# A change to a kernel

A Trainium2 kernel in raw Bass. Each change is traced through the code before it is run; then its result is given, and at the end why.

## The inputs

The reference program's inputs, by name, type and shape:

~~~text
x: float32 [4, 128, 64, 160]
L0_conv_w1: float32 [128, 128]
L0_conv_b1: float32 [128]
L0_conv_g1: float32 [128]
L0_conv_be1: float32 [128]
L0_conv_m1: float32 [128]
L0_conv_v1: float32 [128]
L0_conv_off_w: float32 [27, 256, 3, 3]
L0_conv_off_b: float32 [27]
L0_conv_dcn_w: float32 [128, 128, 3, 3]
L0_conv_dcn_b: float32 [128]
L0_conv_g2: float32 [128]
L0_conv_be2: float32 [128]
L0_conv_m2: float32 [128]
L0_conv_v2: float32 [128]
L1_conv_kernel_td: float32 [128, 1, 9, 128]
L1_conv_kernel_dt: float32 [128, 1, 9, 128]
L1_conv_kernel_lr: float32 [128, 1, 9, 128]
L1_conv_kernel_rl: float32 [128, 1, 9, 128]
~~~

## The kernel

This version passes the check below. Parts that the changes do not touch are left out, as marked.

~~~python
from contextlib import ExitStack
import numpy as np
import concourse.bass as bass
from concourse import mybir
F32 = mybir.dt.float32
F32R = mybir.dt.float32r
I32 = mybir.dt.int32
U32 = mybir.dt.uint32
ALU = mybir.AluOpType
ACT = mybir.ActivationFunctionType
B, C, H, W = 4, 128, 64, 160
WP = W + 2
P = 128
PIX = H * WP
TILES = PIX // P
GROUPS = TILES // 3
GW = 3 * P
TAPS = 9
TG = 24
FLIP = TG * 512
FEAT = (H + 2) * WP + 2
# ... lines 22 to 25 left out
CH = 27
BR = 4
BANDS = H // BR
SH, SW = H + 8, W + 8
XR = 8
FREE = 1
# ... lines 32 to 34 left out
def shape_constants():
    c = np.zeros((P, N_CONST), np.float32)
    at = 0
# ... lines 38 to 53 left out
def build(nc, x, consts, params, w1t, offw, offb, dcnw, sweepw, out):
# ... lines 55 to 63 left out
    with ExitStack() as ctx:
        def sb(name, shape, dt=F32):
            return ctx.enter_context(nc.sbuf_tensor(name, shape, dt))
        def sem(name):
            return ctx.enter_context(nc.semaphore(name))
# ... lines 69 to 75 left out
        at = 0
# ... lines 77 to 86 left out
        select = cst[0:96, at:at + 3 * CH].rearrange("p (a o) -> p a o", a=3)
        inv1, inv2, c1, c2 = (bn[:, k:k + 1] for k in (2, 3, 4, 5))
        stat = sb("stat", [P, 2 * BANDS, 6])
        mv = sb("mv", [P, 2])
        dev = sb("dev", [P, 4])
        norm = sb("norm", [P, 2, 2])
        SHARED = 5920
        arena = sb("arena", [P, FLIP + FEAT + SHARED])
        def carve(start):
            at = [start]
            def part(n):
                a = arena[:, at[0]:at[0] + n]
                at[0] += n
                assert at[0] <= FLIP + FEAT + SHARED
                return a
            return part
        part = carve(0)
        flip = part(FLIP)
        feat = part(FEAT)
        raw = part(4 * BR * WP).rearrange("p (s r w) -> p s r w", s=4, w=WP)
        fband = part(2 * BR * W).rearrange("p (s r w) -> p s r w", s=2, w=W)
        stage = part(2 * 512).rearrange("p (s n) -> p s n", s=2)
        tband = part(2 * 512).rearrange("p (s t c) -> p s t c", s=2, c=C)
        part = carve(FLIP + FEAT)
        ysb = part(GW + 2)
        off = part(CH * 27).rearrange("p (t o) -> p t o", o=27)
        pyx = part(CH * 18)
        fl_f = part(CH * 18)
        gt = part(CH * 18)
        mask = part(CH * 9)
        wa = part(CH * 9)
        wb = part(CH * 9)
        wout = part(CH * 36)
        ridx = part(CH * 9)
# ... lines 121 to 135 stand in the diff
        res = sb("res", [P, 3, 2, P])
        pre = sb("pre", [P, 3, P])
        mid = sb("mid", [P, 3, P])
        samp = sb("samp", [P, 3, 3, P])
        def bank(name, shape):
            return ctx.enter_context(nc.psum_tensor(name, shape, F32))
        pt = [bank(f"pt{u}", [P, 512]) for u in range(3)]
# ... lines 143 to 149 stand in the diff
        raw_in = [sem(f"raw_in{s}") for s in range(4)]
        raw_used = sem("raw_used")
        raw_saved = [sem(f"raw_saved{s}") for s in range(4)]
        stat_step = sem("stat_step")
        avg_mm = sem("avg_mm")
        std_done = sem("std_done")
        norm_ready = sem("norm_ready")
        flip_zero = sem("flip_zero")
        edges_zero = sem("edges_zero")
# ... lines 159 to 184 left out
        blended = sem("blended")
        pt_mm = sem("pt_mm")
        samp_ready = sem("samp_ready")
        acc_mm = sem("acc_mm")
        pre_ready = sem("pre_ready")
        pre_sum = sem("pre_sum")
# ... lines 191 to 208 stand in the diff
        V_STEPS, H_STEPS = H - 1, W - 1
        NXR = H // XR
        LAST = B * GROUPS
        def before(g, j):
            return (g, j - 1) if j else (g - 1, 2)
        def program(e, loop):
            def group(g, items=(), first=False, hooks=((), (), ())):
                for j in range(3):
                    if j < len(items):
                        items[j]()
                    if j == 2 and len(items) == 4:
                        items[3]()
                    e.tile(g, j, first and j == 0, first, hooks[j])
            def prepare_alone(b):
                e.begin(b)
                with loop(0, 2) as i:
# ... lines 225 to 227 left out
                with loop(0, 4) as i:
# ... lines 229 to 231 left out
                with loop(0, TG // 2) as i:
                    e.table_rows(b, i)
                e.offsets_begin(b)
                for c in range(3):
                    with loop(0, 9) as i:
# ... lines 237 to 239 left out
            def prepare_between(b, g0):
                e.begin(b)
                for i in range(2):
                    group(g0 + i, [lambda q=q: e.statistics(b, i, q) for q in range(4)], first=(g0 + i == 0))
                e.image_norm(b)
                with loop(0, 4) as i:
                    group(i + (g0 + 2), [lambda q=q: e.band(b, i, q) for q in range(2)])
                e.save_feat(b)
                with loop(0, 3) as i:
                    group(i + (g0 + 6), [lambda q=q: e.table_rows(b, 4 * i + q) for q in range(4)])
                e.offsets_begin(b)
                for c in range(3):
                    if (g0 + 9 + 3 * c) % GROUPS == 0:
                        e.gate((g0 + 9 + 3 * c) // GROUPS)
                    with loop(0, 3) as i:
                        group(i + (g0 + 9 + 3 * c), [lambda q=q: e.offsets(b, c, 3 * i + q) for q in range(3)])
                    if c:
# ... lines 257 to 268 stand in the diff
            for b in range(1, B):
                prepare_between(b, 18 * (b - 1))
                e.save_weights(b, 2)
            e.gate(2)
            e.gate(3)
            group(54)
            e.sweep_load(0)
            group(55)
            e.sweep_begin(0)
# ... lines 278 to 299 stand in the diff
            e.sweep_load(1)
# ... lines 301 to 317 stand in the diff
            return [9 * i // n for i in range(n)]
        class Idle:
            def nothing(self, *a):
                pass
            start = end = begin = statistics = image_norm = band = save_feat = table_rows = offsets = offsets_begin = nothing
            weights = save_weights = gate = tile = last_tile = sweep_load = sweep_begin = sweep_weights = nothing
            row_step = turn_corner = col_step = sweep_end = nothing
        def row_count(p, sweep, t):
            return t + (2 * p + sweep) * V_STEPS
        def col_count(p, sweep, t):
            return t + (2 * p + sweep - 2) * H_STEPS
        def row_at(sweep, t):
            return bass.ds(t + 5, 1) if sweep == 0 else bass.ds(t * -1 + (4 + H - 2), 1)
        def col_at(sweep, t):
            return bass.ds(t + 5, 1) if sweep == 2 else bass.ds(t * -1 + (4 + W - 2), 1)
        block = ctx.enter_context(nc.Block())
        @block.sync
        def _(sp):
            class Loads(Idle):
                def start(self):
                    for count in (feat_done, tband_ready, y_ready, off_done, sel_mm):
                        sp.sem_inc(count, FREE)
                    for count in (*raw_saved, *tband_saved, *out_saved, *mid_saved):
                        sp.sem_inc(count, 16 * FREE)
                    sp.dma_start(cst[:], consts).then_inc(const_in, 16)
                    sp.dma_start(prm[:], params).then_inc(const_in, 16)
                    sp.dma_start(w1_sb[:], w1t).then_inc(const_in, 16)
                    sp.dma_start(offw_sb[:], offw).then_inc(const_in, 16)
                    sp.dma_start(offb_sb[:], offb.partition_broadcast(P)).then_inc(const_in, 16)
                    sp.dma_start(dcn_sb[:], dcnw).then_inc(const_in, 16)
                    sp.wait_ge(zeroed, 1)
                    for corner, back in enumerate(BACKS):
                        for lo, hi in ((0, FRONT - back), (NTR - back, NTR)):
                            for r in range(lo, hi, P):
                                n = min(P, hi - r)
                                for rows, row0 in table_of:
                                    sp.dma_start(rows[row0 + r:row0 + r + n, corner * C:(corner + 1) * C],
                                                 tband[0:n, 0, 0]).then_inc(edge_saved, 16)
                def gate(self, b):
                    sp.wait_ge(wout_saved, 48 * (b + 1))
                    sp.wait_ge(iout_saved, 48 * (b + 1))
                    sp.wait_ge(feat_saved, 16 * (b + 1))
                    for s in range(4):
                        sp.wait_ge(raw_saved[s], 64 * (b + 1) + 16 * FREE)
                def store_mid(self, g, j):
                    sp.wait_ge(mid_ready, 3 * g + (j + 1))
                    sp.dma_start(mid_pos[:, bass.ds(g * GW + j * P, P)], mid[:, j, :]).then_inc(mid_saved[j], 16)
                def tile(self, g, j, first, first_group, hooks):
                    if not first_group:
                        sp.wait_ge(blended, 81 * g + 27 * (j - 2))
                    sp.dma_start(wts[:, j], wts_d[:, bass.ds(g * 108 + j * 36, 36)].rearrange("p (k c) -> p k c", c=4)).then_inc(wts_in[j], 16)
                    if not first_group:
                        sp.wait_ge(fetched[j], 144 * g)
                    sp.dma_start(idx[:, j], idx_d[:, bass.ds(g * 27 + j * 9, 9)]).then_inc(idx_in[j], 16)
                    if not first_group:
                        self.store_mid(g - 1, j)
                    sp.dma_start(res[:, j, 0, :], feat_pos[:, bass.ds(g * GW + j * P, P)]).then_inc(res_in[j], 16)
                    sp.dma_start(res[:, j, 1, :], x_pos[:, bass.ds(g * GW + j * P, P)]).then_inc(res_in[j], 16)
                def last_tile(self):
# ... lines 377 to 387 stand in the diff
                                sp.wait_ge(out_saved[s], 16 * i + 16 * ((NXR // 2) * (2 * p + im) + FREE))
                                sp.dma_start(xres[:, s], mid_img[:, 2 * p + im, bass.ds((2 * i + s) * XR, XR), 0:W]).then_inc(xres_in[s], 16)
                def end(self):
                    for s in range(2):
                        sp.wait_ge(out_saved[s], 16 * ((NXR // 2) * B + FREE))
            program(Loads(), sp.Fori)
        @block.gpsimd
        def _(pool):
            class Gathers(Idle):
                def start(self):
                    pool.memset(flip, 0.0).then_inc(flip_zero, 1)
                def gate(self, b):
# ... lines 400 to 402 left out
                    for s in range(2):
                        pool.wait_ge(tband_saved[s], 64 * (TG // 2) * (b + 1) + 16 * FREE)
                def tile(self, g, j, first, first_group, hooks):
                    pool.wait_ge(idx_in[j], 16 * g + 16)
                    if not first_group:
                        pool.wait_ge(pt_mm, 9 * g + (3 * j - 6))
                    pool.sem_inc(fetch_begun, 1)
                    for k in range(TAPS):
# ... lines 411 to 415 left out
        def _(pe):
# ... lines 417 to 421 left out
            def turn(g, j, u, first):
# ... lines 423 to 425 left out
                for k in range(3):
                    mm = pe.transpose(pt[u][:, k * P:(k + 1) * P], corners[:, j, 3 * u + k, 0:C], ident)
                mm.then_inc(pt_mm, 1)
            def product(g, j, u):
# ... lines 430 to 432 left out
                for k in range(3):
                    mm = pe.matmul(pacc[:, 0:P], dcn_sb[:, 3 * u + k, :], samp[:, u, k, :],
                                   start=(u == 0 and k == 0), stop=(u == 2 and k == 2))
                mm.then_inc(acc_mm, 1)
            class Products(Idle):
                def start(self):
                    pe.wait_ge(const_in, 96)
                def image_norm(self, b):
                    pe.wait_ge(off_done, GROUPS * b + FREE)
# ... lines 442 to 444 left out
                def band(self, b, i, q):
                    for s in range(2):
                        n = 4 * i + (BANDS * b + 2 * q + s)
                        pe.wait_ge(f_ready, n + 1)
                        pe.wait_ge(feat_done, n + FREE)
                        for h, ps in enumerate((pa, pb)):
                            mm = pe.matmul(ps[:, 0:2 * W], w1_sb[:], fband[:, s, 2 * h:2 * h + 2, :], start=True, stop=True)
                        mm.then_inc(feat_mm, 1)
                def save_feat(self, b):
                    pe.wait_ge(feat_done, BANDS * (b + 1) + FREE)
                def table_rows(self, b, m):
                    for s, ps in enumerate((pa, pb)):
                        pe.wait_ge(staged, 2 * m + (TG * b + s + 1))
                        pe.wait_ge(tband_ready, 2 * m + (TG * b + s + FREE - 1) if b else 2 * m + (s + FREE))
                        for t in range(4):
                            mm = pe.transpose(ps[:, t * P:(t + 1) * P], stage[:, s, t * P:(t + 1) * P], ident)
                        mm.then_inc(turned, 1)
                def offsets_begin(self, b):
                    pe.wait_ge(tband_ready, TG * (b + 1) + FREE)
                def offsets(self, b, c, i):
                    n = i + (GROUPS * b + 9 * c)
                    pe.wait_ge(y_ready, n + FREE)
                    for k in range(6):
                        src = (flip, feat)[k // 3]
                        mm = pe.matmul(pa[0:96, 0:GW + 2], offw_sb[:, k, :], src[:, bass.ds(i * GW + (9 * c * GW + (k % 3) * WP), GW + 2)],
                                       start=(k == 0), stop=(k == 5))
                    mm.then_inc(conv_mm, 1)
                    pe.wait_ge(y_ready, n + (1 + FREE))
                    pe.wait_ge(off_done, n + FREE)
                    for t in range(3):
                        for kx in range(3):
                            mm = pe.matmul(pb[:, t * CH:(t + 1) * CH], ysb[0:96, t * P + kx:t * P + kx + P], select[:, kx, :],
                                           start=(kx == 0), stop=(kx == 2))
                    mm.then_inc(sel_mm, 1)
                def tile(self, g, j, first, first_group, hooks):
                    lag = [] if first else [
                        (-0.5, lambda: turn(*before(g, j), 2, first_group and j == 1)),
                        (0.5, lambda: product(*before(g, j), 1)),
                        (1.5, lambda: product(*before(g, j), 2))]
# ... lines 484 to 490 stand in the diff
                def last_tile(self):
                    turn(LAST - 1, 2, 2, False)
                    product(LAST - 1, 2, 1)
                    product(LAST - 1, 2, 2)
                def sweep_begin(self, p):
                    pe.wait_ge(off_done, GROUPS * B + FREE)
# ... lines 497 to 524 stand in the diff
        def _(act):
            def root(n):
                act.wait_ge(stat_step, 5 * n + 4)
                act.activation(dev[:, 3:4], dev[:, 2:3], ACT.Sqrt).then_inc(std_done, 1)
            def scale_corner(g, j, u):
                if u == 0:
                    act.wait_ge(wts_in[j], 16 * g + 16)
                    act.wait_ge(fetched[j], 144 * g + 144)
                for k in range(3 * u, 3 * u + 3):
                    op = act.activation(corners[:, j, k, 0:C], corners[:, j, k, 0:C], ACT.Copy, scale=wts[:, j, k, 0:1])
                op.then_inc(scaled, 1)
            def keep_samples(g, j, u, first):
                act.wait_ge(pt_mm, 9 * g + (3 * j + u + 1))
                if not first:
                    act.wait_ge(acc_mm, 9 * g + (3 * j + u - 2))
                act.copy(samp[:, u].rearrange("p k n -> p (k n)"), pt[u][:, 0:3 * P]).then_inc(samp_ready, 1)
            def normalize(g, j, first_group):
                act.wait_ge(acc_mm, 9 * g + (3 * j + 3))
                if not first_group:
                    act.wait_ge(mid_ready, 3 * g + (j - 2))
                act.activation(pre[:, j], pacc[:, 0:P], ACT.Identity, bias=c2, scale=inv2).then_inc(pre_ready, 1)
            class Activations(Idle):
# ... lines 547 to 555 left out
                def load(self, b, at, q, second):
                    if second:
                        for s in range(2):
                            act.wait_ge(raw_saved[2 * q + s], 16 * at + 16 * (4 * b + FREE))
                    else:
                        act.wait_ge(raw_used, 4 * at + (16 * b + 2 * q + 1))
                    for s in range(2):
                        rows = bass.ds(at * 16 + (8 * q + 4 * s), BR)
                        act.dma_start(raw[:, 2 * q + s, :, 0:W], x[b, :, rows, :]).then_inc(raw_in[2 * q + s], 16)
# ... lines 565 to 601 left out
                def save_feat(self, b):
                    act.wait_ge(feat_done, BANDS * (b + 1) + FREE)
                    act.dma_start(feat_pos[:, b * PIX:(b + 1) * PIX], feat[:, WP + 1:WP + 1 + PIX]).then_inc(feat_saved, 16)
                    for s in range(2):
                        act.wait_ge(tband_saved[s], 64 * (TG // 2) * b + 16 * FREE)
                def table_rows(self, b, m):
                    for s, ps in enumerate((pa, pb)):
                        act.wait_ge(turned, 2 * m + (TG * b + s + 3))
                        act.wait_ge(tband_saved[s], 64 * m + (64 * (TG // 2) * b + 16 * FREE))
                        act.copy(tband[:, s].rearrange("p t c -> p (t c)"), ps[:, 0:512]).then_inc(tband_ready, 1)
                    for s in range(2):
                        act.wait_ge(tband_ready, 2 * m + (TG * b + s + 1 + FREE))
                        for corner, back in enumerate(BACKS):
                            table, row0 = table_of[b]
                            rows = table[bass.ds(m * 1024 + (row0 + FRONT - back + 512 * s), 512), corner * C:(corner + 1) * C]
                            act.dma_start(rows.rearrange("(t p) c -> p t c", p=P), tband[:, s]).then_inc(tband_saved[s], 16)
                def offsets(self, b, c, i):
                    n = i + (GROUPS * b + 9 * c)
                    act.wait_ge(conv_mm, n + 1)
                    act.wait_ge(sel_mm, n + FREE)
                    act.copy(ysb[0:96, :], pa[0:96, 0:GW + 2]).then_inc(y_ready, 1)
                def offsets_begin(self, b):
                    for s in range(2):
                        act.wait_ge(tband_saved[s], 64 * (TG // 2) * (b + 1) + 16 * FREE)
                    for s in range(4):
                        act.wait_ge(raw_saved[s], 64 * (b + 1) + 16 * FREE)
                def weights(self, b, c):
                    act.wait_ge(off_done, GROUPS * b + 9 * (c + 1) + FREE)
                    act.wait_ge(calc, 14 * (3 * b + c))
                    act.activation(mask.rearrange("p (t k) -> p t k", k=9), off[:, :, 18:27], ACT.Sigmoid).then_inc(mask_ready, 1)
                def save_weights(self, b, c):
                    act.wait_ge(wout_ready, 2 * (3 * b + c + 1))
                    t0 = b * TILES + c * CH
# ... lines 635 to 649 stand in the diff
                def sweep_load(self, p):
                    act.wait_ge(pads_zero, 1)
                    if p:
                        act.wait_ge(out_ready, 2 * NXR)
                    for j in range(3):
                        act.wait_ge(mid_saved[j], 16 * (2 * GROUPS * (p + 1) + FREE))
                    for im in range(2):
                        act.dma_start(state[:, im, 4:4 + H, 4:4 + W], mid_img[:, 2 * p + im, :, 0:W]).then_inc(state_in[im], 16)
                def sweep_begin(self, p):
                    for im in range(2):
                        root(B + 2 * p + im)
                        act.wait_ge(norm_ready, B + 2 * p + im + 1)
# ... lines 662 to 667 stand in the diff
                            for s in range(2):
                                act.wait_ge(out_ready, 2 * i + (NXR * (2 * p + im) + s + 1))
                                act.dma_start(out[2 * p + im, :, bass.ds((2 * i + s) * XR, XR), :], xres[:, s]).then_inc(out_saved[s], 16)
            program(Activations(), act.Fori)
        @block.vector
        def _(dve):
            def group_norm(n, im):
# ... lines 675 to 678 left out
                dve.tensor_tensor(dev[:, 0:1], mv[:, 0:1], pa[:, 0:1], ALU.subtract).then_inc(stat_step, 1)
                dve.wait_ge(stat_step, s0 + 2)
                dve.scalar_tensor_tensor(out=dev[:, 1:2], in0=dev[:, 0:1], scalar=dev[:, 0:1], in1=mv[:, 1:2],
                                         op0=ALU.mult, op1=ALU.add).then_inc(stat_step, 1)
                dve.wait_ge(avg_mm, 2 * n + 2)
                dve.tensor_scalar(dev[:, 2:3], pa[:, 1:2], EPS, None, ALU.add).then_inc(stat_step, 1)
# ... lines 685 to 687 left out
                dve.scalar_tensor_tensor(out=norm[:, im, 1:2], in0=pa[:, 0:1], scalar=-1.0, in1=norm[:, im, 0:1],
                                         op0=ALU.mult, op1=ALU.mult).then_inc(norm_ready, 1)
            def rows_and_weights(b, c):
# ... lines 691 to 697 left out
                link(dve.tensor_tensor(pyx.rearrange("p (t k v) -> p t k v", t=CH, v=2),
                                       off[:, :, 0:18].rearrange("p t (k v) -> p t k v", v=2),
                                       yx_of[:, c * CH:(c + 1) * CH, :].unsqueeze(2).to_broadcast([P, CH, TAPS, 2]), ALU.add))
# ... lines 701 to 714 left out
                dve.tensor_scalar(iout[:], ridx, float(table_of[b][1] + FRONT + WP + 1), None, ALU.add).then_inc(wout_ready, 1)
# ... lines 716 to 723 left out
                dve.tensor_tensor(wq[:, :, 0], wb, wq[:, :, 1], ALU.subtract).then_inc(wout_ready, 1)
                dve.wait_ge(wout_ready, 2 * (n + 1))
                dve.sem_inc(calc, 1)
            def finish_tile(g, j):
                dve.wait_ge(pre_ready, 3 * g + (j + 1))
                dve.wait_ge(res_in[j], 32 * g + 32)
                dve.tensor_tensor(pre[:, j], pre[:, j], res[:, j, 0], ALU.add).then_inc(pre_sum, 1)
                dve.wait_ge(pre_sum, 3 * g + (j + 1))
                dve.wait_ge(mid_saved[j], 16 * g + 16 * FREE)
                dve.scalar_tensor_tensor(out=mid[:, j], in0=pre[:, j], scalar=0.0, in1=res[:, j, 1],
                                         op0=ALU.max, op1=ALU.add).then_inc(mid_ready, 1)
            def blend(g, j, u, c):
                for k in range(3):
# ... lines 737 to 739 left out
                    dve.scalar_tensor_tensor(out=tap[:, 0:C], in0=tap[:, c * C:(c + 1) * C],
                                             scalar=wts[:, j, 3 * u + k, c:c + 1], in1=tap[:, 0:C],
                                             op0=ALU.mult, op1=ALU.add).then_inc(blended, 1)
            class Vectors(Idle):
                def start(self):
                    dve.memset(arena[:, FLIP + FEAT:FLIP + FEAT + SHARED], 0.0).then_inc(zeroed, 1)
                    dve.sem_inc(raw_used, 3)
                    dve.sem_inc(flipped, 2)
                    dve.sem_inc(turned, 2)
                    dve.wait_ge(const_in, 96)
                    pr = prm[:].rearrange("p (l v) -> p l v", v=5)
                    dve.tensor_scalar(bn[:, 0:2], pr[:, :, 4], EPS, None, ALU.add).then_inc(bn_step, 1)
                    dve.wait_ge(bn_step, 2)
                    dve.reciprocal(bn[:, 0:2], bn[:, 6:8]).then_inc(bn_step, 1)
                    dve.wait_ge(bn_step, 3)
                    dve.tensor_tensor(bn[:, 2:4], bn[:, 0:2], pr[:, :, 1], ALU.mult)
                    dve.tensor_tensor(bn[:, 6:8], pr[:, :, 0], pr[:, :, 3], ALU.subtract).then_inc(bn_step, 1)
                    dve.wait_ge(bn_step, 4)
                    for l in range(2):
                        op = dve.scalar_tensor_tensor(out=bn[:, 4 + l:5 + l], in0=bn[:, 6 + l:7 + l], scalar=bn[:, 2 + l:3 + l],
# ... lines 760 to 767 stand in the diff
                        for h in range(2):
                            op = dve.bn_stats(stat[:, bass.ds(16 * i + (4 * q + 2 * s + h), 1), :].rearrange("p a s -> p (a s)"),
                                              raw[:, 2 * (q % 2) + s, 2 * h:2 * h + 2, 0:W])
                        op.then_inc(raw_used, 1)
                def image_norm(self, b):
                    dve.wait_ge(raw_used, 16 * (b + 1) + 3)
# ... lines 774 to 778 left out
                def band(self, b, i, q):
                    for s in range(2):
                        dve.wait_ge(f_ready, 4 * i + (BANDS * b + 2 * q + s + 1))
                        rows = flip[:, bass.ds((i * 16 + (8 * q + 4 * s + 1)) * WP, BR * WP)].rearrange("p (r w) -> p r w", w=WP)
                        dve.tensor_copy(rows[:, :, 1:1 + W], fband[:, s, :, ::-1]).then_inc(flipped, 1)
# ... lines 784 to 789 left out
                def offsets(self, b, c, i):
                    dve.wait_ge(sel_mm, i + (GROUPS * b + 9 * c + 1 + FREE))
                    dve.tensor_tensor(off[:, bass.ds(3 * i, 3), :], pb[:, 0:3 * CH].rearrange("p (t o) -> p t o", t=3),
                                      offb_sb[:].unsqueeze(1).to_broadcast([P, 3, CH]), ALU.add).then_inc(off_done, 1)
                def offsets_begin(self, b):
                    for s in range(2):
                        dve.wait_ge(tband_saved[s], 64 * (TG // 2) * (b + 1) + 16 * FREE)
                    for s in range(4):
                        dve.wait_ge(raw_saved[s], 64 * (b + 1) + 16 * FREE)
                    dve.wait_ge(feat_mm, BANDS * (b + 1))
                    dve.wait_ge(turned, TG * (b + 1) + 2)
                def weights(self, b, c):
                    dve.wait_ge(off_done, GROUPS * b + 9 * (c + 1) + FREE)
                    rows_and_weights(b, c)
                def tile(self, g, j, first, first_group, hooks):
                    spots = hook_spots(len(hooks))
                    for phase in range(9):
                        u, c = phase // 3, phase % 3 + 1
                        for i, spot in enumerate(spots):
                            if spot == phase:
                                hooks[i]()
# ... lines 811 to 813 left out
                    if not first:
                        finish_tile(*before(g, j))
                def last_tile(self):
                    finish_tile(LAST - 1, 2)
                def sweep_load(self, p):
                    if p == 0:
# ... lines 820 to 826 stand in the diff
                            for cols in (slice(0, 4), slice(4 + W, SW)):
                                op = dve.memset(state[:, im, 4:4 + H, cols], 0.0)
                        op.then_inc(pads_zero, 1)
                def sweep_begin(self, p):
                    for im in range(2):
                        dve.wait_ge(state_in[im], 16 * (p + 1))
                        with dve.Fori(0, H // 2) as i:
                            dve.bn_stats(stat[:, bass.ds(i, 1), :].rearrange("p a s -> p (a s)"),
                                         state[:, im, bass.ds(2 * i + 4, 2), 4:4 + W]).then_inc(state_stats, 1)
                        dve.wait_ge(state_stats, (H // 2) * (2 * p + im + 1))
                        group_norm(B + 2 * p + im, im)
                    inner = state[:, 1, 4:4 + H, 4:4 + W]
                    dve.wait_ge(norm_ready, B + 2 * p + 2)
# ... lines 840 to 894 stand in the diff
                                dve.wait_ge(xres_in[s], 16 * i + 16 * ((NXR // 2) * (2 * p + im) + 1))
                                dve.tensor_tensor(xres[:, s], xres[:, s], state[:, im, bass.ds((2 * i + s) * XR + 4, XR), 4:4 + W],
                                                  ALU.add).then_inc(out_ready, 1)
            program(Vectors(), dve.Fori)
def kernel(x, L0_conv_w1, L0_conv_b1, L0_conv_g1, L0_conv_be1, L0_conv_m1, L0_conv_v1, L0_conv_off_w, L0_conv_off_b,
# ... lines 900 to 903 left out
    offw = np.zeros((C, 2, 3, 3, 32), np.float32)
    offw[..., :CH] = np.asarray(L0_conv_off_w).reshape(CH, 2, C, 3, 3).transpose(2, 1, 3, 4, 0)
    arrays = {
# ... lines 907 to 912 left out
        "offw": offw.reshape(C, 6, 96),
        "offb": np.asarray(L0_conv_off_b),
        "dcnw": np.asarray(L0_conv_dcn_w).reshape(C, C, TAPS).transpose(1, 2, 0),
        "sweepw": np.stack([np.asarray(a)[:, 0].transpose(2, 1, 0) for a in (
# ... lines 917 to 924 left out
    args.append(nc.dram_tensor("out_0", (B, C, H, W), F32, kind="ExternalOutput").ap())
# ... lines 926 to 928 left out
~~~

## The check

Each version is built for the chip and then run in the instruction-level simulator with its race detector on. The run must end, and the outputs must be finite and agree with the reference within bounds. A version can fail by a data race, a semaphore race, a deadlock, NaN or inf, wrong values, a read of memory that it has not written, or a refusal by the build. The simulator fills memory that was never written with NaN and refuses most reads of bytes that still belong to an earlier tile.

## Change 1, to the kernel above

~~~diff
--- before.py
+++ after.py
@@ -121,15 +121,16 @@
         part = carve(0)
         state = part(2 * SH * SW).rearrange("p (b h w) -> p b h w", b=2, w=SW)
         wstage = part(TAPS * C)
-        xres = part(2 * XR * W).rearrange("p (s r w) -> p s r w", s=2, w=W)
+        xres_flat = part(2 * XR * W)
+        xres = xres_flat.rearrange("p (s r w) -> p s r w", s=2, w=W)
         fl_i = sb("fl_i", [P, CH * 18], I32)
         iout = sb("iout", [P, CH * 9], U32)
+        wcol = (wstage, xres_flat[:, 0:TAPS * C])
         sw_hi = sb("sw_hi", [P, TAPS, C], F32R)
         sw_lo = sb("sw_lo", [P, TAPS, C], F32R)
         row_hi = sb("row_hi", [P, 2, SW], F32R)
         row_lo = sb("row_lo", [P, 2, SW], F32R)
-        col_hi = sb("col_hi", [P, 2, SH], F32R)
-        col_lo = sb("col_lo", [P, 2, SH], F32R)
+        col = sb("col", [P, 2, 2, SH])
         corners = sb("corners", [P, 3, TAPS, 4 * C])
         wts = sb("wts", [P, 3, TAPS, 4])
         idx = sb("idx", [P, 3, TAPS], U32)
@@ -143,7 +144,7 @@
         pacc = bank("pacc", [P, 512])
         pa = bank("pa", [P, 512])
         pb = bank("pb", [P, 512])
-        pl = [bank(f"pl{u}", [P, 512]) for u in range(2)]
+        pl = bank("pl", [P, 512])
         const_in = sem("const_in")
         zeroed = sem("zeroed")
         bn_step = sem("bn_step")
@@ -191,18 +192,18 @@
         mid_ready = sem("mid_ready")
         mid_saved = [sem(f"mid_saved{s}") for s in range(3)]
         wstage_in = sem("wstage_in")
+        wleft_in = sem("wleft_in")
         wstage_split = sem("wstage_split")
         pads_zero = sem("pads_zero")
         state_in = [sem(f"state_in{s}") for s in range(2)]
         state_norm = sem("state_norm")
-        tap_mm = [sem(f"tap_mm{s}") for s in range(2)]
-        row_hi_ready = [sem(f"row_hi_ready{s}") for s in range(2)]
-        row_lo_ready = [sem(f"row_lo_ready{s}") for s in range(2)]
-        row_new = [sem(f"row_new{s}") for s in range(2)]
+        row_mm = sem("row_mm")
+        row_new = sem("row_new")
+        row_hi_ready = sem("row_hi_ready")
+        row_lo_ready = sem("row_lo_ready")
         col_mm = sem("col_mm")
-        col_hi_ready = sem("col_hi_ready")
-        col_lo_ready = sem("col_lo_ready")
-        col_new = sem("col_new")
+        col_ready = sem("col_ready")
+        col_kept = sem("col_kept")
         xres_in = [sem(f"xres_in{s}") for s in range(2)]
         out_ready = sem("out_ready")
         out_saved = [sem(f"out_saved{s}") for s in range(2)]
@@ -257,12 +258,11 @@
                         e.save_weights(b, c - 1)
                     e.weights(b, c)
             def row_hooks(p, sweep, i):
-                sub = [lambda q=q: e.row_step(p, sweep, 9 * i + q // 2, q % 2) for q in range(18)]
-                return [sub[3 * t:3 * t + 3] for t in range(6)]
-            def col_hooks(p, sweep, i, par):
-                sub = [lambda q=q: e.col_step(p, sweep, 26 * i + q, (q + par) % 2) for q in range(26)]
-                cuts = (0, 4, 8, 13, 17, 21, 26)
-                return [sub[cuts[t]:cuts[t + 1]] for t in range(6)]
+                sub = [lambda q=q: e.row_step(p, sweep, 21 * i + q) for q in range(21)]
+                return [sub[21 * t // 12:21 * (t + 1) // 12] for t in range(12)]
+            def col_hooks(p, sweep, t0, n):
+                sub = [lambda q=q: e.col_step(p, sweep, t0 + q, (q + H_STEPS * sweep) % 2) for q in range(n)]
+                return [sub[n * t // 3:n * (t + 1) // 3] for t in range(3)]
             e.start()
             prepare_alone(0)
             e.gate(0)
@@ -278,22 +278,18 @@
             g0 = 56
             for sweep in range(2):
                 e.sweep_weights(0, sweep)
-                with loop(0, 7) as i:
+                with loop(0, 3) as i:
                     hooks = row_hooks(0, sweep, i)
-                    group(2 * i + g0, hooks=hooks[0:3])
-                    group(2 * i + (g0 + 1), hooks=hooks[3:6])
-                g0 += 14
+                    for k in range(4):
+                        group(4 * i + (g0 + k), hooks=hooks[3 * k:3 * k + 3])
+                g0 += 12
             e.turn_corner(0)
             for sweep in range(2, 4):
-                par = (H_STEPS * sweep) % 2
                 e.sweep_weights(0, sweep)
-                with loop(0, 6) as i:
-                    hooks = col_hooks(0, sweep, i, par)
-                    group(2 * i + g0, hooks=hooks[0:3])
-                    group(2 * i + (g0 + 1), hooks=hooks[3:6])
-                for t in range(156, H_STEPS):
-                    e.col_step(0, sweep, t, (t + par) % 2)
-                g0 += 12
+                with loop(0, 13) as i:
+                    group(i + g0, hooks=col_hooks(0, sweep, 12 * i, 12))
+                group(g0 + 13, hooks=col_hooks(0, sweep, 156, H_STEPS - 156))
+                g0 += 14
             assert g0 == LAST
             e.last_tile()
             e.sweep_end(0)
@@ -301,17 +297,16 @@
             e.sweep_begin(1)
             for sweep in range(2):
                 e.sweep_weights(1, sweep)
-                with loop(0, V_STEPS) as i:
-                    for im in range(2):
-                        e.row_step(1, sweep, i, im)
+                with loop(0, V_STEPS // 3) as i:
+                    for q in range(3):
+                        e.row_step(1, sweep, 3 * i + q)
             e.turn_corner(1)
             for sweep in range(2, 4):
-                par = (H_STEPS * sweep) % 2
                 e.sweep_weights(1, sweep)
                 with loop(0, H_STEPS // 2) as i:
                     for q in range(2):
-                        e.col_step(1, sweep, 2 * i + q, (q + par) % 2)
-                e.col_step(1, sweep, H_STEPS - 1, (H_STEPS - 1 + par) % 2)
+                        e.col_step(1, sweep, 2 * i + q, (q + H_STEPS * sweep) % 2)
+                e.col_step(1, sweep, H_STEPS - 1, (H_STEPS - 1 + H_STEPS * sweep) % 2)
             e.sweep_end(1)
             e.end()
         def hook_spots(n):
@@ -377,11 +372,22 @@
                     for j in range(3):
                         self.store_mid(LAST - 1, j)
                 def sweep_weights(self, p, sweep):
-                    w = 4 * p + sweep
                     sp.wait_ge(pads_zero, 1)
-                    sp.wait_ge(wstage_split, 2 * w)
-                    sp.dma_start(wstage, sweepw[:, sweep]).then_inc(wstage_in, 16)
+                    if sweep < 2:
+                        sp.wait_ge(wstage_split, 2 * (2 * p + sweep))
+                    if sweep == 0 and p:
+                        sp.wait_ge(col_mm, H_STEPS * 2 * p)
+                    if sweep == 2:
+                        sp.wait_ge(wstage_split, 2 * (2 * p + 2))
+                    if sweep == 3 and p:
+                        for s in range(2):
+                            sp.wait_ge(out_saved[s], 16 * (NXR * p + FREE))
+                    if sweep == 3:
+                        sp.dma_start(wcol[1], sweepw[:, sweep]).then_inc(wleft_in, 16)
+                    else:
+                        sp.dma_start(wstage, sweepw[:, sweep]).then_inc(wstage_in, 16)
                 def sweep_end(self, p):
+                    sp.wait_ge(col_mm, 2 * H_STEPS * (p + 1))
                     for im in range(2):
                         with sp.Fori(0, NXR // 2) as i:
                             for s in range(2):
@@ -484,7 +490,7 @@
                     own = [(2.9, lambda: turn(g, j, 0, first)), (5.9, lambda: turn(g, j, 1, first)),
                            (6.5, lambda: product(g, j, 0))]
                     spots = hook_spots(len(hooks))
-                    ahead = [(spots[i] - 2.5 if len(hooks) == 3 else spots[i - 1] + 0.1 if i else -1.0,
+                    ahead = [(spots[i - 1] + 0.1 if i else -1.0,
                               lambda i=i: hooks[i]()) for i in range(len(hooks))]
                     for _, piece in sorted(lag + own + ahead, key=lambda at: at[0]):
                         piece()
@@ -497,28 +503,29 @@
                     for im in range(2):
                         group_average(B + 2 * p + im)
                 def sweep_weights(self, p, sweep):
-                    pe.wait_ge(wstage_split, 2 * (4 * p + sweep + 1))
-                def row_step(self, p, sweep, t, im):
+                    if sweep < 2:
+                        pe.wait_ge(wstage_split, 2 * (2 * p + sweep + 1))
+                    elif sweep == 2:
+                        pe.wait_ge(wstage_in, 16 * (3 * p + 3))
+                    else:
+                        pe.wait_ge(wleft_in, 16 * (p + 1))
+                def row_step(self, p, sweep, t):
                     n = row_count(p, sweep, t)
-                    pe.wait_ge(row_new[im], n + (p + 1))
+                    pe.wait_ge(row_hi_ready, n + (p + 1))
                     for part in range(3):
                         if part == 2:
-                            pe.wait_ge(row_lo_ready[im], n + (p + 1))
+                            pe.wait_ge(row_lo_ready, n + (p + 1))
                         for k in range(TAPS):
-                            mm = pe.matmul(pl[im][:, 0:W], (sw_lo if part == 1 else sw_hi)[:, k, :],
-                                           (row_lo if part == 2 else row_hi)[:, im, k:k + W],
+                            mm = pe.matmul(pl[:, 0:2 * W], (sw_lo if part == 1 else sw_hi)[:, k, :],
+                                           (row_lo if part == 2 else row_hi)[:, :, k:k + W],
                                            start=(part == 0 and k == 0), stop=(part == 2 and k == TAPS - 1))
-                    mm.then_inc(tap_mm[im], 1)
+                    mm.then_inc(row_mm, 1)
                 def col_step(self, p, sweep, t, par):
                     n = col_count(p, sweep, t)
-                    pe.wait_ge(col_hi_ready, n + (p + 1))
-                    for part in range(3):
-                        if part == 2:
-                            pe.wait_ge(col_lo_ready, n + (p + 1))
-                        for k in range(TAPS):
-                            mm = pe.matmul(pl[par][:, 0:2 * H], (sw_lo if part == 1 else sw_hi)[:, k, :],
-                                           (col_lo if part == 2 else col_hi)[:, :, k:k + H],
-                                           start=(part == 0 and k == 0), stop=(part == 2 and k == TAPS - 1))
+                    pe.wait_ge(col_ready, n + (p + 1))
+                    for k in range(TAPS):
+                        mm = pe.matmul(pl[:, 0:2 * H], wcol[sweep - 2].rearrange("p (k o) -> p k o", o=C)[:, k, :], col[:, par, :, k:k + H],
+                                       start=(k == 0), stop=(k == TAPS - 1))
                     mm.then_inc(col_mm, 1)
             program(Products(), pe.Fori)
         @block.scalar
@@ -635,15 +642,16 @@
                     act.dma_start(wts_d[:, t0 * 36:(t0 + CH) * 36], wout).then_inc(wout_saved, 16)
                     act.dma_start(idx_d[:, t0 * 9:(t0 + CH) * 9], iout[:]).then_inc(iout_saved, 16)
                 def tile(self, g, j, first, first_group, hooks):
-                    scale_corner(g, j, 0)
+                    pieces = [(-1, lambda: scale_corner(g, j, 0)), (0.3, lambda: scale_corner(g, j, 1)),
+                              (0.4, lambda: scale_corner(g, j, 2)), (3.5, lambda: keep_samples(g, j, 0, first)),
+                              (6.4, lambda: keep_samples(g, j, 1, first))]
                     if not first:
-                        keep_samples(*before(g, j), 2, first_group and j == 1)
-                    scale_corner(g, j, 1)
-                    scale_corner(g, j, 2)
-                    if not first:
-                        normalize(*before(g, j), first_group)
-                    keep_samples(g, j, 0, first)
-                    keep_samples(g, j, 1, first)
+                        pieces += [(-0.2, lambda: keep_samples(*before(g, j), 2, first_group and j == 1)),
+                                   (2.5, lambda: normalize(*before(g, j), first_group))]
+                    spots = hook_spots(len(hooks))
+                    pieces += [(spots[i] + 1.2, hooks[i]) for i in range(len(hooks))]
+                    for _, piece in sorted(pieces, key=lambda at: at[0]):
+                        piece()
                 def last_tile(self):
                     keep_samples(LAST - 1, 2, 2, False)
                     normalize(LAST - 1, 2, False)
@@ -662,6 +670,11 @@
                         if im == 0:
                             inner = state[:, im, 4:4 + H, 4:4 + W]
                             act.activation(inner, inner, ACT.Identity, bias=norm[:, im, 1:2], scale=norm[:, im, 0:1]).then_inc(state_norm, 1)
+                def col_step(self, p, sweep, t, par):
+                    n = col_count(p, sweep, t)
+                    act.wait_ge(col_ready, n + (p + 2))
+                    act.copy(state[:, :, 4:4 + H, col_at(sweep, t)].rearrange("p b h w -> p b (h w)"),
+                             col[:, 1 - par, :, 4:4 + H]).then_inc(col_kept, 1)
                 def sweep_end(self, p):
                     for im in range(2):
                         with act.Fori(0, NXR // 2) as i:
@@ -760,8 +773,9 @@
                                                       in1=pr[:, l, 2:3], op0=ALU.mult, op1=ALU.add)
                     op.then_inc(bn_step, 1)
                     dve.memset(feat, 0.0).then_inc(flip_zero, 1)
-                    for edge in (row_hi, row_lo, col_hi, col_lo):
-                        dve.memset(edge[:].bitcast(F32), 0.0).then_inc(edges_zero, 1)
+                    for edge in (row_hi[:].bitcast(F32), row_lo[:].bitcast(F32), col[:]):
+                        dve.memset(edge, 0.0).then_inc(edges_zero, 1)
+                    dve.sem_inc(col_kept, 2)
                 def statistics(self, b, i, q):
                     for s in range(2):
                         dve.wait_ge(raw_in[2 * (q % 2) + s], 32 * i + 16 * (8 * b + q // 2 + 1))
@@ -820,7 +834,7 @@
                         dve.wait_ge(conv_mm, GROUPS * B)
                         dve.wait_ge(feat_saved, 16 * B)
                         dve.wait_ge(wout_saved, 48 * B)
-                        dve.wait_ge(edges_zero, 4)
+                        dve.wait_ge(edges_zero, 3)
                         for im in range(2):
                             for rows in (slice(0, 4), slice(4 + H, SH)):
                                 dve.memset(state[:, im, rows, :], 0.0)
@@ -840,55 +854,47 @@
                     dve.tensor_scalar(inner, inner, norm[:, 1, 0:1], norm[:, 1, 1:2], ALU.mult, ALU.add).then_inc(state_norm, 1)
                     dve.wait_ge(state_norm, 2 * p + 2)
                     if p:
-                        for im in range(2):
-                            dve.wait_ge(tap_mm[im], 2 * V_STEPS * p)
-                    for im in range(2):
-                        row = state[:, im, 4, 4:4 + W]
-                        dve.tensor_copy(row_hi[:, im, 4:4 + W], row).then_inc(row_new[im], 1)
-                        dve.wait_ge(row_new[im], (2 * V_STEPS + 1) * p + 1)
-                        dve.tensor_tensor(row_lo[:, im, 4:4 + W], row, row_hi[:, im, 4:4 + W].bitcast(F32), ALU.subtract).then_inc(row_lo_ready[im], 1)
+                        dve.wait_ge(row_mm, 2 * V_STEPS * p)
+                    self.split_row(state[:, :, 4, 4:4 + W], 2 * V_STEPS * p, p)
+                def split_row(self, row, n, p):
+                    dve.tensor_scalar(row_hi[:, :, 4:4 + W], row, 1.0, None, ALU.mult).then_inc(row_hi_ready, 1)
+                    dve.wait_ge(row_hi_ready, n + (p + 1))
+                    dve.tensor_tensor(row_lo[:, :, 4:4 + W], row, row_hi[:, :, 4:4 + W].bitcast(F32),
+                                      ALU.subtract).then_inc(row_lo_ready, 1)
                 def sweep_weights(self, p, sweep):
-                    w = 4 * p + sweep
-                    if sweep in (1, 2):
-                        for im in range(2):
-                            dve.wait_ge(tap_mm[im], V_STEPS * (2 * p + sweep))
-                    elif w:
-                        dve.wait_ge(col_mm, H_STEPS * (2 * p + (1 if sweep == 3 else 0)))
-                    dve.wait_ge(wstage_in, 16 * (w + 1))
+                    if sweep > 1:
+                        return
+                    w = 2 * p + sweep
+                    if w:
+                        dve.wait_ge(row_mm, V_STEPS * w)
+                    dve.wait_ge(wstage_in, 16 * (3 * p + sweep + 1))
                     taps = wstage.rearrange("p (k o) -> p k o", o=C)
                     dve.tensor_copy(sw_hi[:], taps).then_inc(wstage_split, 1)
                     dve.wait_ge(wstage_split, 2 * w + 1)
                     dve.tensor_tensor(sw_lo[:], taps, sw_hi[:].bitcast(F32), ALU.subtract).then_inc(wstage_split, 1)
-                def row_step(self, p, sweep, t, im):
+                def row_step(self, p, sweep, t):
                     n = row_count(p, sweep, t)
-                    row = state[:, im, row_at(sweep, t), 4:4 + W]
-                    taps = pl[im][:, 0:W].unsqueeze(1)
-                    dve.wait_ge(tap_mm[im], n + 1)
-                    dve.scalar_tensor_tensor(out=row_hi[:, im:im + 1, 4:4 + W], in0=taps, scalar=0.0, in1=row, op0=ALU.max, op1=ALU.add)
-                    dve.scalar_tensor_tensor(out=row, in0=taps, scalar=0.0, in1=row, op0=ALU.max, op1=ALU.add).then_inc(row_new[im], 1)
-                    dve.wait_ge(row_new[im], n + (p + 2))
-                    dve.tensor_tensor(row_lo[:, im:im + 1, 4:4 + W], row, row_hi[:, im:im + 1, 4:4 + W].bitcast(F32),
-                                      ALU.subtract).then_inc(row_lo_ready[im], 1)
+                    row = state[:, :, row_at(sweep, t), 4:4 + W].rearrange("p b h w -> p b (h w)")
+                    dve.wait_ge(row_mm, n + 1)
+                    dve.scalar_tensor_tensor(out=row, in0=pl[:, 0:2 * W].rearrange("p (b w) -> p b w", b=2), scalar=0.0,
+                                             in1=row, op0=ALU.max, op1=ALU.add).then_inc(row_new, 1)
+                    dve.wait_ge(row_new, n + 1)
+                    self.split_row(row, n + 1, p)
                 def turn_corner(self, p):
-                    for im in range(2):
-                        dve.wait_ge(row_new[im], (2 * V_STEPS + 1) * (p + 1))
+                    dve.wait_ge(row_new, 2 * V_STEPS * (p + 1))
                     if p:
                         dve.wait_ge(col_mm, 2 * H_STEPS * p)
-                    col = state[:, :, 4:4 + H, 4]
-                    dve.tensor_copy(col_hi[:, :, 4:4 + H], col).then_inc(col_hi_ready, 1)
-                    dve.wait_ge(col_hi_ready, (2 * H_STEPS + 1) * p + 1)
-                    dve.tensor_tensor(col_lo[:, :, 4:4 + H], col, col_hi[:, :, 4:4 + H].bitcast(F32), ALU.subtract).then_inc(col_lo_ready, 1)
+                        dve.wait_ge(col_kept, 2 * H_STEPS * p + 2)
+                    dve.tensor_copy(col[:, 0, :, 4:4 + H], state[:, :, 4:4 + H, 4]).then_inc(col_ready, 1)
                 def col_step(self, p, sweep, t, par):
                     n = col_count(p, sweep, t)
-                    col = state[:, :, 4:4 + H, col_at(sweep, t)].rearrange("p b h w -> p b (h w)")
-                    taps = pl[par][:, 0:2 * H].rearrange("p (b h) -> p b h", b=2)
+                    old = state[:, :, 4:4 + H, col_at(sweep, t)].rearrange("p b h w -> p b (h w)")
                     dve.wait_ge(col_mm, n + 1)
-                    dve.scalar_tensor_tensor(out=col_hi[:, :, 4:4 + H], in0=taps, scalar=0.0, in1=col, op0=ALU.max, op1=ALU.add).then_inc(col_hi_ready, 1)
-                    dve.scalar_tensor_tensor(out=col, in0=taps, scalar=0.0, in1=col, op0=ALU.max, op1=ALU.add).then_inc(col_new, 1)
-                    dve.wait_ge(col_new, n + 1)
-                    dve.tensor_tensor(col_lo[:, :, 4:4 + H], col, col_hi[:, :, 4:4 + H].bitcast(F32), ALU.subtract).then_inc(col_lo_ready, 1)
+                    dve.wait_ge(col_kept, n + 1)
+                    dve.scalar_tensor_tensor(out=col[:, 1 - par, :, 4:4 + H], in0=pl[:, 0:2 * H].rearrange("p (b h) -> p b h", b=2),
+                                             scalar=0.0, in1=old, op0=ALU.max, op1=ALU.add).then_inc(col_ready, 1)
                 def sweep_end(self, p):
-                    dve.wait_ge(col_new, 2 * H_STEPS * (p + 1))
+                    dve.wait_ge(col_kept, 2 * H_STEPS * (p + 1) + 2)
                     for im in range(2):
                         with dve.Fori(0, NXR // 2) as i:
                             for s in range(2):
~~~

### Trace

1. The diff, in order.
 - Arena: `xres_flat` named; `wcol = (wstage, xres_flat[:, 0:TAPS * C])`; `col_hi`/`col_lo` become F32 `col` [P,2,2,72].
 - PSUM: two `pl` banks become one.
 - Semaphores: new `wleft_in`, `row_mm`, single `row_*`, `col_ready`, `col_kept`.
 - Hooks and loops: 3 trips of 4 groups (rows), 13 trips of 1 group plus one (columns); the p=1 loops likewise.
 - Sync: `sweep_weights` has new waits and a second destination; `sweep_end` waits on `col_mm`.
 - PE: both images per row matmul; columns in plain F32.
 - ACT: `tile` becomes a sorted list; `col_step` copies into `state`.
 - DVE: `edges_zero` 3, `sem_inc(col_kept, 2)`, `split_row`, new row and column steps.

2. Space. `state` 24192 elements, `wstage` 1152 (to 25344), `xres_flat` 2560 (to 27904); the limit is 12288+10694+5920 = 28902. `wcol[1]` takes 1152 of 2560. `col` holds 288 elements, as the removed pair did. PSUM: 3 pt, pacc, pa, pb, pl = 7 banks; a row output is 320 fp32, under 512. Fits.

3. Trip counts. Rows: 3×21 = 63 = V_STEPS; cuts 21t//12 give 1,2,2,2 repeated, sum 21. Columns: 13×12 = 156, then 3, sum 159. Groups: 56+12+12+14+14 = 108 = LAST. Every step and tile is issued once.

4. Does one `pl` bank race between PE and DVE? Row n: DVE waits `row_mm >= n+1`, reads `pl` with the increment on `row_new`, waits `row_new >= n+1`, then `split_row` raises `row_hi_ready`. PE starts row n+1 only at `row_hi_ready >= n+1+(p+1)`. p=0: the initial split gives 1, step 0 gives 2, and PE at n=1 waits 2. p=1: 127 from p=0 plus one is 128, and PE at n=126 waits 128. Columns: the DVE instruction that reads `pl` itself raises `col_ready`, for which PE waits. At the corner, `col_ready` follows `row_new >= 126(p+1)`. No bank conflict.

5. Row operands. `row_hi` and `row_lo` are overwritten only after `row_mm >= n+1`, so all 27 matmuls have ended. PE waits `row_lo_ready` n+p+1 before part 2. `split_row` reads `row` after its `row_new` wait, and `row_hi` after its `row_hi_ready` wait. These matter because the Trainium skill's Vector page says the pipeline drain does not make a same-engine read-after-write safe; each such pair here has its wait. Reads k:k+160 reach 168 = SW, pads zeroed. The stt has one PSUM input and one SBUF input, which is legal.

6. Is `col` overwritten while still read? Step n reads `col[par]` and writes `col[1-par]`. The previous readers of `col[1-par]` are PE step n-1 (closed by `col_mm >= n+1`) and the ACT copy of step n-2. DVE waits `col_kept >= n+1`; with 2 given at the start this means n-1 copies, namely steps 0..n-2. Exact, with nothing to spare. The ACT copy of n-1 reads `col[par]`, disjoint from the write.

7. Parity. Sweep 2: par = t%2, so t=158 writes `col[1]`. Sweep 3: 159·3 is odd, so t=0 has par 1. Its last step t=158 has par 1 again. 12i, 156 and 2i are even, so Python parities hold. `turn_corner` fills `col[0]`, and sweep 2 starts at par 0, for p=1 too.

8. Does DVE read a stale `old` at the sweep change? Sweep 3 t=0 (n=159) reads column 162, written by the ACT copy of n=157, the 158th. The wait `col_kept >= 160` means 158 copies. Closed, exactly. Middle trip t=80, n=239 reads column 82, copied at n=77, long past. The last, t=158, reads column 4, untouched since the rows. ACT writes column t only after `col_ready >= n+p+2`, which the DVE instruction reading that column raises. Neighbouring columns are different bytes.

9. Ends. `sweep_end` waits `col_kept` 318(p+1)+2: all copies. ACT's reload of `state` for p=1 waits `out_ready` 16, which follows. `turn_corner(1)` waits `col_mm` 318 and `col_kept` 320, then brings `col_ready` from 319 to 320; PE n=318 waits 320 and ACT waits 321. Consistent.

10. Weights. `wstage_in` gets three loads per p. DVE waits 16, 32, then 64, 80; PE waits 48, 96. Load 1 needs `wstage_split` 2, load 2 needs 4, so no two overlap on the semaphore and DVE has finished reading. Load p=1 sweep 0 waits `col_mm` 318, beyond sweep 2's readers. p=1 sweep 2 waits split 8 = 2·4. `sw_hi` is rewritten after `row_mm` 63, 126, 189.

11. Does `wcol[1]` collide with `xres`? p=0: loaded after `pads_zero`, which follows the waits on `wout_saved` and others covering the preparation buffers. `sweep_end(0)` now waits `col_mm` 318 before any `xres` load. p=1: the load waits `out_saved[s] >= 16·9`; each s gets 1 plus 8 stores, exactly 9. The second `sweep_end` waits 636. PE waits `wleft_in` 16(p+1). Closed both ways.

12. Deadlock in a four-hook tile. DVE spots 0,2,4,6. PE: hook0, turn(before,2), hook1 at 0.1, products 0.5 and 1.5, hook2 at 2.1, turn 2.9, hook3 at 4.1, turn 5.9, product 6.5. ACT: scale 0, keep(before,2), scales 1 and 2, hook0 1.2, normalize 2.5, hook1 3.2, keep0 3.5, hook2 5.2, keep1 6.4, hook3 7.2. DVE hook2 needs PE 2.1 and ACT 1.2; PE 2.1 needs DVE hook1. DVE hook3 needs PE 4.1 and ACT 3.2, behind normalize, which needs PE 1.5, which needs keep(before,2). ACT keep0 needs PE 2.9, needing blends 0..2 only. DVE hook0 and hook1 need the preceding tile's ACT 5.2 and 7.2, whose needs lie in that tile. All edges point backwards in phase. Without hooks the ACT order equals the old one.

13. Deadlock at sweep changes. DVE `sweep_weights` for sweep 1 waits `row_mm` 63; PE issued it in the last tile. Sync's wait for split 4 follows tiles already loaded. No cycle.

14. Legality. F32 stationary with F32 moving [P,2,64] matches the `dcn_sb` product. `tensor_scalar` writes F32R as its producer role requires. The row's `(h w)` merge has h of size 1 and is harmless in layout. `edges_zero` is 3 for three memsets. Unprinted lines could hold another use of a renamed object; nothing printed shows one.

15. Forecast. No fault is found. The riskiest access is DVE's read of column 162 against ACT's write, closed by `dve.wait_ge(col_kept, n + 1)` with the starting 2. Remaining doubt lies in the builder's treatment of the row view and the F32R output.

Verdict before the run: it passes the check (chance of passing: 86 in 100).

### Result

The version passed the check.

## Why change 1 passed

A near version failed with a semaphore race:

~~~text
SemaphoreRace: PE (I-15310) waits for semaphore $163 wstage_in >= 112, which can be met by SP (I-2873) (incremented it to 112) and also by SP (I-2884) (incremented it to 128): on hardware the wait may pass after either.
~~~

From that version to this one:

~~~diff
--- before.py
+++ after.py
@@ -193,4 +193,5 @@
         mid_saved = [sem(f"mid_saved{s}") for s in range(3)]
         wstage_in = sem("wstage_in")
+        wleft_in = sem("wleft_in")
         wstage_split = sem("wstage_split")
         pads_zero = sem("pads_zero")
@@ -382,5 +383,8 @@
                         for s in range(2):
                             sp.wait_ge(out_saved[s], 16 * (NXR * p + FREE))
-                    sp.dma_start(wcol[1] if sweep == 3 else wstage, sweepw[:, sweep]).then_inc(wstage_in, 16)
+                    if sweep == 3:
+                        sp.dma_start(wcol[1], sweepw[:, sweep]).then_inc(wleft_in, 16)
+                    else:
+                        sp.dma_start(wstage, sweepw[:, sweep]).then_inc(wstage_in, 16)
                 def sweep_end(self, p):
                     sp.wait_ge(col_mm, 2 * H_STEPS * (p + 1))
@@ -502,6 +506,8 @@
                     if sweep < 2:
                         pe.wait_ge(wstage_split, 2 * (2 * p + sweep + 1))
+                    elif sweep == 2:
+                        pe.wait_ge(wstage_in, 16 * (3 * p + 3))
                     else:
-                        pe.wait_ge(wstage_in, 16 * (4 * p + sweep + 1))
+                        pe.wait_ge(wleft_in, 16 * (p + 1))
                 def row_step(self, p, sweep, t):
                     n = row_count(p, sweep, t)
@@ -862,5 +868,5 @@
                     if w:
                         dve.wait_ge(row_mm, V_STEPS * w)
-                    dve.wait_ge(wstage_in, 16 * (4 * p + sweep + 1))
+                    dve.wait_ge(wstage_in, 16 * (3 * p + sweep + 1))
                     taps = wstage.rearrange("p (k o) -> p k o", o=C)
                     dve.tensor_copy(sw_hi[:], taps).then_inc(wstage_split, 1)
~~~

The place that could most easily break is the weight load of sweep 3 in the second pass. Sync issues it right after the load of sweep 2: apart from the `pads_zero` wait, met since the first pass, its only guard is `sp.wait_ge(out_saved[s], 16 * (NXR * p + FREE))`, which is about stores of the first pass. So both DMAs can be in flight together.

The near version counted both on `wstage_in`. PE's wait for sweep 2 was 16·(4+2+1) = 112. The message says the load that made it 112 and the load that made it 128 could each meet it. The DMA page gives the same rule: the 16 engines finish independently, so when two DMAs in flight share a semaphore, a wait that counts only the first can pass before the first has landed.

Here sweep 3 uses `.then_inc(wleft_in, 16)` and PE waits `pe.wait_ge(wleft_in, 16 * (p + 1))`. The three loads left on `wstage_in` are chained. Loads for sweeps 1 and 2 wait on `wstage_split`, raised after DVE's own wait on the preceding load. The second pass's first load also waits `col_mm` 318, behind PE's wait for 48. The renumbered waits are 16, 32, 48, 64, 80, 96. The second `wleft_in` load needs `out_saved` 144, reached after `col_mm` 318 and so after PE's wait for 16.

In the first pass, tile loads waiting on `blended` stand between the two loads, which likely explains why the message names 112.

On a chip. No chip run of this version is shown, and a pass in the simulator leaves that open.

The trace in hindsight. The forecast was right. Step 10 decided it: it numbered the `wstage_in` waits 16, 32, 48, 64, 80, 96 and showed that no two of those loads overlap. Step 11 gave the guard of the `wcol[1]` load, `out_saved` 144 = 16·9, and PE's wait on `wleft_in`. Neither step said that sweep 2's and sweep 3's loads can be in flight together in the second pass, which is why the separate semaphore matters.

Steps 12 and 13 partly rest on left-out lines, among them the guards inside `turn` and `product`; step 14 guessed at the builder's rule for the F32R output. The pass settles, for this checker, the doubts over the row view, the F32R output and the deadlock order.

To carry over. When a change gives a staging load a second buffer and drops the wait that kept it behind the previous load, check whether both DMAs can be in flight on one semaphore. Check it in the pass that has no other work between them, and recount every wait if the loads are split over two semaphores.
